# Gated chunkwise linear attention followed by two local-attention transformer layers

A Trainium2 kernel in raw Bass, and a series of changes to it. Each change is traced through the code, then its result is given.

The kernel handles four sequences of 1024 tokens as two pairs; within a pair two units run interleaved through eight chunks of 128 tokens. Every engine walks the same `ORDER` of stages, and each step adds one to that engine's counter semaphore for the unit, so a wait names a step and a chunk through `Done.value`. The sync engine loads `xin[u]` and `tab[u]` (32 on `x_in[u]` per chunk) and copies keys and values into `prevK` and `prevV` (32 on `kv_kept[l][u]` per chunk), while the scalar engine stores `xo[u]` (16 on `stored[u]`). `wait_before` guards buffer reuse against the previous chunk and is skipped in a pair's first chunk. Many views, `QT`, `QmT`, `qkraw` and `qkT` among them, share the buffer `mid[u]`.

## The inputs

The reference program's inputs, by name, type and shape:

~~~text
L0_attn_X: float32 [4, 1024, 256]
L0_attn_q1_w: float32 [256, 256]
L0_attn_k1_w: float32 [256, 256]
L0_attn_k2_w: float32 [256, 256]
L0_attn_gw_w: float32 [1, 16]
L0_attn_sw_w: float32 [1, 16]
L0_attn_c_proj_w: float32 [256, 256]
L0_ffn_wqkv: float32 [2, 256, 1536]
L0_ffn_q_scale: float32 [2, 64]
L0_ffn_k_scale: float32 [2, 64]
L0_ffn_wo: float32 [2, 512, 256]
L0_ffn_ln_g: float32 [2, 256]
L0_ffn_ln_b: float32 [2, 256]
L0_ffn_w1: float32 [2, 256, 1364]
L0_ffn_b1: float32 [2, 1364]
L0_ffn_w2: float32 [2, 682, 256]
L0_ffn_b2: float32 [2, 256]
~~~

## The kernel

This version passes the check below. Parts that the changes do not touch are left out, as marked.

~~~python
from contextlib import ExitStack
import concourse.bass as bass
from concourse import mybir
F32 = mybir.dt.float32
ALU = mybir.AluOpType
ACT = mybir.ActivationFunctionType
AX = mybir.AxisListType
P = 128
D = 256
KD = D // P
BATCH, SEQ = 4, 1024
CHUNKS = SEQ // P
UNITS = 2
PAIRS = BATCH // UNITS
LH, LD = 16, 16
LPAD = 32
LT = LH * LPAD // P
LPT = LH // LT
DEPTH = 2
AH, AD = 8, 64
INNER = AH * AD
AT = INNER // P
HID = 682
HT = (HID + P - 1) // P
HLAST = HID - (HT - 1) * P
QK_SCALE = 8.0
SLOT_OF = (0, 2, 1, 3)
MASKED = -1e30
EPS = 1e-5
LAYER_PE = ["hT", "qk", "v", "qkT", "sa", "sb", "pa", "pb", "av", "oT", "wo", "xs", "h2T", "w1g", "w1a", "w2"]
LAYER_ACT = ["hT", "xph", "qk", "sq", "v", "qkT", "ea", "eb", "pa", "oT", "xph2", "h2T", "gelu"]
LAYER_DVE = ["ss", "ss_clip", "t2", "rot", "sc8", "ma", "nba", "mb", "nbb", "pb", "rden", "on", "x",
             "st_a", "st_b", "ln_agg", "ln_eps", "hn", "hid", "x2"]
LAYER_POOL = ["tab", "t1", "rnorm", "kn", "ln_rstd", "xb2"]
def layered(names):
    return [f"{n}{l}" for l in range(DEPTH) for n in names]
PE_STEPS = ["xT", "qT", "kT", "tok", "cum", "s1a", "s1b", "o1", "shift", "s2a", "s2b", "o2", "OT", "cproj"] \
    + layered(LAYER_PE)
ACT_STEPS = ["XT_halo", "XT", "QT", "QmT", "KT", "K2T", "K2tok", "egate", "lnG", "eL", "O1p", "OT"] \
    + layered(LAYER_ACT)
DVE_STEPS = ["ln0_stats", "ln0_agg", "ln0_eps", "X", "Qm", "K2T", "Ktok", "rdot", "rsum", "K2tok", "gsum", "e1", "sig",
             "G", "R", "Lmin", "Lclip", "Gc", "rGc", "u", "A1a", "A1b", "O1", "dS1", "S1", "En", "En0",
             "A2a", "A2b", "O", "dS2", "S2", "lnc_stats", "lnc_agg", "lnc_eps", "lnc", "mid_x",
             "lnz_stats", "lnz_agg", "lnz_eps", "z"] + layered(LAYER_DVE) \
    + ["lnf_stats", "lnf_agg", "lnf_eps", "lnf", "out"]
POOL_STEPS = ["ln0_rstd", "gdot", "Vu", "acc", "lnc_rstd", "lnz_rstd"] + layered(LAYER_POOL) + ["lnf_rstd"]
LAYER_STAGES = ["h", "qk", "v", "rot", "qkT", "sa", "sb", "pa", "pb", "av", "oT", "wo", "xs", "h2T",
                "w1g", "w1a", "w2"]
STAGES = [(s, None) for s in ("load", "ln0", "xT", "qT", "kT", "tok", "cum", "s1a", "s1b", "o1", "shift",
                              "s2a", "s2b", "o2", "OT", "cproj")] \
    + [(s, l) for l in range(DEPTH) for s in LAYER_STAGES] + [("out", None)]
ORDER = [(s, l, u) for s, l in STAGES for u in range(UNITS)]
class Done:
    def __init__(self, sems, steps):
        assert len(set(steps)) == len(steps)
        self.sems, self.steps, self.at = sems, steps, {n: i + 1 for i, n in enumerate(steps)}
    def value(self, step, chunk):
        return chunk * len(self.steps) + self.at[step]
def build(nc, x, xpos, q1T, k1T, k2T, gw, sw, cT, wqkv, qs, ks, wo, lg, lb, w1, b1, w2, b2, out):
    with ExitStack() as ctx:
        def sb(name, *shape):
            return ctx.enter_context(nc.sbuf_tensor(name, [P, *shape], F32))
        def sem(name):
            return ctx.enter_context(nc.semaphore(name))
        ident, shift, last, tri, ones = (sb(n, P) for n in ("ident", "shift", "last", "tri", "ones"))
        band = sb("band", 2 * P)
        heads = sb("heads", LPT * LD)
# ... lines 68 to 81 left out
        def per_unit(name, *shape):
            return [sb(f"{name}{u}", *shape) for u in range(UNITS)]
        xin, x1, X = per_unit("xin", D), per_unit("x1", D), per_unit("X", D)
        tab, tabl = per_unit("tab", 4, AD), per_unit("tabl", 4, AD)
        XT = per_unit("XT", KD, P + 1)
# ... lines 87 to 107 left out
        QT = [m[:, 0:516].rearrange("p (t n) -> p t n", t=LT) for m in mid]
        QmT = [m[:, 516:1032].rearrange("p (t n) -> p t n", t=LT) for m in mid]
        KT = [m[:, 1032:1544].rearrange("p (t n) -> p t n", t=LT) for m in mid]
        K2T = [m[:, 1544:2056].rearrange("p (t n) -> p t n", t=LT) for m in mid]
        qkraw = [m[:, 0:1024] for m in mid]
        qkrot = [m[:, 1024:2048] for m in mid]
        qkT = [m[:, 0:1024].rearrange("p (s t n) -> p s t n", s=2, t=AT) for m in mid]
        on = [m[:, 1024:1536] for m in mid]
        oT = [m[:, 1536:2048].rearrange("p (t n) -> p t n", t=AT) for m in mid]
        slA = [ctx.enter_context(nc.psum_tensor(f"slA{u}", [P, 1024], F32)) for u in range(UNITS)]
        slB = [ctx.enter_context(nc.psum_tensor(f"slB{u}", [P, 1024], F32)) for u in range(UNITS)]
        pe_done = Done([sem(f"pe_done{u}") for u in range(UNITS)], PE_STEPS)
        act_done = Done([sem(f"act_done{u}") for u in range(UNITS)], ACT_STEPS)
        dve_done = Done([sem(f"dve_done{u}") for u in range(UNITS)], DVE_STEPS)
        pool_done = Done([sem(f"pool_done{u}") for u in range(UNITS)], POOL_STEPS)
        x_in = [sem(f"x_in{u}") for u in range(UNITS)]
        kv_kept = [[sem(f"kv_kept{l}_{u}") for u in range(UNITS)] for l in range(DEPTH)]
        stored = [sem(f"stored{u}") for u in range(UNITS)]
        w_first, w_rest, stage_in, padded, made, made2 = (sem(n) for n in (
            "w_first", "w_rest", "stage_in", "padded", "made", "made2"))
        class Prog:
            def __init__(self, eng, done):
                self.eng, self.done, self.n = eng, done, [0] * UNITS
            def start(self, chunk, first):
                self.chunk, self.first, self.n = chunk, first, [0] * UNITS
            def wait(self, done, u, step):
                self.eng.wait_ge(done.sems[u], done.value(step, self.chunk))
            def wait_before(self, done, u, step):
                if not self.first:
                    self.eng.wait_ge(done.sems[u], done.value(step, self.chunk) - len(done.steps))
            def inc(self, u, step):
                assert self.done.steps[self.n[u]] == step, (self.done.steps[self.n[u]], step)
                self.n[u] += 1
                return self.done.sems[u], 1
        def walk(eng, prog, stage):
            with eng.Fori(0, PAIRS) as pair:
                for u in range(UNITS):
                    eng.wait_ge(stored[u], pair * CHUNKS * 16)
                prog.start(pair * CHUNKS, True)
                prog.pair, prog.c = pair, 0
                for s, l, u in ORDER:
                    stage(s, l, u)
                with eng.Fori(1, CHUNKS) as c:
                    prog.start(pair * CHUNKS + c, False)
                    prog.pair, prog.c = pair, c
                    for s, l, u in ORDER:
                        stage(s, l, u)
        block = ctx.enter_context(nc.Block())
        @block.sync
        def _(sp):
            def load(dst, src, s):
                sp.dma_start(dst, src).then_inc(s, 16)
            for i, w in enumerate((q1T, k1T, k2T)):
                load(big[0][:, 512 * i:512 * i + 512].rearrange("p (k n) -> p k n", k=KD),
                     w.rearrange("(k p) n -> p k n", p=P), stage_in)
            load(gwb[:, :], gw.partition_broadcast(P), w_first)
            load(swb[:, :], sw.partition_broadcast(P), w_first)
            load(cw[:, :, :], cT.rearrange("(k p) n -> p k n", p=P), w_first)
            for l in range(DEPTH):
                load(wqkv_s[l][:, :, :], wqkv[l].rearrange("(k p) n -> p k n", p=P), w_rest)
                load(wo_s[l][:, :, :], wo[l].rearrange("(k p) n -> p k n", p=P), w_rest)
                load(w1_s[l][:, :, :], w1[l].rearrange("(k p) n -> p k n", p=P), w_rest)
                load(w2_s[l][:, 0:HT - 1, :], w2[l, 0:(HT - 1) * P].rearrange("(k p) n -> p k n", p=P), w_rest)
                load(w2_s[l][0:HLAST, HT - 1, :], w2[l, (HT - 1) * P:HID], w_rest)
                for i, s in ((0, qs), (2, ks)):
                    row = s[l].rearrange("(a n) -> a n", a=1)
                    half = AD // 2
                    load(scales[l][:, i, :], row.partition_broadcast(P), w_rest)
                    load(scales[l][:, i + 1, 0:half], row[:, half:AD].partition_broadcast(P), w_rest)
                    load(scales[l][:, i + 1, half:AD], row[:, 0:half].partition_broadcast(P), w_rest)
                load(b2b[l][:, :], b2[l].rearrange("(a n) -> a n", a=1).partition_broadcast(P), w_rest)
                with nc.allow_non_contiguous_dma("bias columns, once"):
                    load(lgc[l][:, :], lg[l].rearrange("(k p) -> p k", p=P), w_rest)
                    load(lbc[l][:, :], lb[l].rearrange("(k p) -> p k", p=P), w_rest)
                    for dst, o in ((b1a, 0), (b1g, HID)):
                        load(dst[l][:, 0:HT - 1], b1[l, o:o + (HT - 1) * P].rearrange("(k p) -> p k", p=P), w_rest)
                        load(dst[l][0:HLAST, HT - 1:HT],
                             b1[l, o + (HT - 1) * P:o + HID].rearrange("(p k) -> p k", k=1), w_rest)
            prog = Prog(sp, None)
            def stage(s, l, u):
                if s == "load":
                    prog.wait_before(dve_done, u, "mid_x")
                    prog.wait_before(pool_done, u, f"tab{DEPTH - 1}")
                    row = (prog.pair * UNITS + u) * SEQ + prog.c * P
                    sp.dma_start(xin[u][:, :], x[bass.ds(row, P), :]).then_inc(x_in[u], 16)
                    sp.dma_start(tab[u][:, :, :].rearrange("p a n -> p (a n)"),
                                 xpos[bass.ds(prog.c * P, P), :]).then_inc(x_in[u], 16)
                if s == "oT":
                    prog.wait(pe_done, u, f"av{l}")
                    sp.dma_start(prevK[l][u][:, :, :], qkT[u][:, 1, :, :]).then_inc(kv_kept[l][u], 16)
                    sp.dma_start(prevV[l][u][:, :], vcur[u][:, :]).then_inc(kv_kept[l][u], 16)
            walk(sp, prog, stage)
            for u in range(UNITS):
                sp.wait_ge(stored[u], PAIRS * CHUNKS * 16)
                for l in range(DEPTH):
                    sp.wait_ge(kv_kept[l][u], PAIRS * CHUNKS * 32)
        @block.gpsimd
        def _(pool):
            g = nc.gpsimd
            for t, v in ((ident, 0.0), (shift, 0.0), (last, 0.0), (tri, 1.0), (ones, 1.0), (band, 0.0),
                         (row0, 1.0), (zero, 0.0), (mhalf, -0.5), (heads, 1.0)):
                g.memset(t[:, :], v).then_inc(made, 1)
            for t in (*Ktok, *K2tok, q1w, k1w, k2w):
                g.memset(t[:], 0.0).then_inc(made, 1)
            pool.wait_ge(made, 10 + 2 * UNITS + 3)
            def sel(t, pattern, base, mult, op, fill):
                g.affine_select(out=t, in_=t, pattern=pattern, base=base, channel_multiplier=mult,
                                compare_op=op, fill=fill).then_inc(made2, 1)
# ... lines 216 to 223 left out
            sel(hv, [[-LPAD, LPT], [0, LD]], 0, 1, ALU.is_ge, 0.0)
            pool.wait_ge(made2, 8)
            sel(hv, [[LPAD, LPT], [0, LD]], LPAD - 1, -1, ALU.is_ge, 0.0)
            pool.wait_ge(w_first, 16 * 3)
            pool.wait_ge(w_rest, 16 * 2 * 18)
            prog = Prog(pool, pool_done)
            W, WB, I = prog.wait, prog.wait_before, prog.inc
            def rstd_of(u, name):
                W(dve_done, u, name + "_eps")
                g.tensor_tensor(rstd[u][:, :], ve[u][:, :], mhalf[:, 0:1], ALU.pow).then_inc(*I(u, name + "_rstd"))
            def stage(s, l, u):
                if s == "ln0":
                    rstd_of(u, "ln0")
                elif s == "tok":
                    W(dve_done, u, "X")
                    g.tensor_tensor(scr2[u][:, :].rearrange("p (h d) -> p h d", h=LH),
                                    X[u][:, :].rearrange("p (h d) -> p h d", h=LH),
                                    gwb[:, None, :].to_broadcast([P, LH, LD]), ALU.mult).then_inc(*I(u, "gdot"))
                elif s == "cum":
                    W(dve_done, u, "u")
                    g.tensor_tensor(Vu[u][:, :].rearrange("p (h d) -> p h d", h=LH),
                                    X[u][:, :].rearrange("p (h d) -> p h d", h=LH),
                                    uu[u][:, :, None].to_broadcast([P, LH, LD]), ALU.mult).then_inc(*I(u, "Vu"))
                    prev = zero[:, 0:LH] if prog.first else acc[u][:, :]
                    g.tensor_tensor(acc[u][:, :], prev, logG[u][:, :], ALU.add).then_inc(*I(u, "acc"))
                elif s == "cproj":
                    rstd_of(u, "lnc")
                    rstd_of(u, "lnz")
                elif s == "h":
                    pool.wait_ge(x_in[u], (prog.chunk + 1) * 32)
                    g.tensor_tensor(tabl[u][:, :, :], tab[u][:, :, :], scales[l][:, :, :],
                                    ALU.mult).then_inc(*I(u, f"tab{l}"))
                elif s == "rot":
                    W(pool_done, u, f"tab{l}")
                    W(act_done, u, f"qk{l}")
                    g.tensor_tensor(qkrot[u].rearrange("p (s h d) -> p s h d", s=2, h=AH),
                                    qkraw[u].rearrange("p (s h d) -> p s h d", s=2, h=AH),
                                    tabl[u][:, 0:4:2, None, :].to_broadcast([P, 2, AH, AD]),
                                    ALU.mult).then_inc(*I(u, f"t1{l}"))
                    W(dve_done, u, f"ss_clip{l}")
                    g.tensor_tensor(rnorm[u][:, :], ssq[u][:, :], mhalf[:, :], ALU.pow).then_inc(*I(u, f"rnorm{l}"))
                    W(pool_done, u, f"rnorm{l}")
                    W(dve_done, u, f"rot{l}")
                    k = qkrot[u][:, INNER:2 * INNER].rearrange("p (h d) -> p h d", h=AH)
                    g.tensor_tensor(k, k, rnorm[u][:, AH:2 * AH, None].to_broadcast([P, AH, AD]),
                                    ALU.mult).then_inc(*I(u, f"kn{l}"))
                elif s == "xs":
                    W(dve_done, u, f"ln_eps{l}")
                    g.tensor_tensor(rstd[u][:, :], ve[u][:, :], mhalf[:, 0:1], ALU.pow).then_inc(*I(u, f"ln_rstd{l}"))
                elif s == "w1g":
                    W(act_done, u, f"xph2{l}")
                    W(dve_done, u, f"hn{l}")
                    g.tensor_tensor(X[u][:, :], X[u][:, :], b2b[l][:, :], ALU.add).then_inc(*I(u, f"xb2{l}"))
                elif s == "out":
                    rstd_of(u, "lnf")
            walk(pool, prog, stage)
        @block.scalar
        def _(act):
            def A(out_, in_, func, **kw):
                return nc.scalar.activation(out_, in_, func, **kw)
            act.wait_ge(stage_in, 48)
            act.wait_ge(made, 10 + 2 * UNITS + 3)
            for i, w in enumerate((q1w, k1w, k2w)):
                A(w[:, :, :, 0:LD], big[0][:, 512 * i:512 * i + 512].rearrange("p (k h d) -> p k h d", k=KD, h=LH),
                  ACT.Copy).then_inc(padded, 1)
            act.wait_ge(padded, 3)
            act.wait_ge(made2, 9)
            act.wait_ge(w_rest, 16 * 2 * 18)
            prog = Prog(act, act_done)
            W, WB, I = prog.wait, prog.wait_before, prog.inc
            def stage(s, l, u):
                if s == "ln0":
                    WB(pe_done, u, "tok")
                    halo = zero[:, 0:KD, None] if prog.first else XT[u][:, :, P:P + 1]
                    A(XT[u][:, :, 0:1], halo, ACT.Copy).then_inc(*I(u, "XT_halo"))
                elif s == "xT":
                    W(pe_done, u, "xT")
                    W(act_done, u, "XT_halo")
                    A(XT[u][:, :, 1:P + 1], slA[u][:, 0:D].rearrange("p (k n) -> p k n", k=KD),
                      ACT.Copy).then_inc(*I(u, "XT"))
                elif s == "qT":
                    W(pe_done, u, "qT")
                    q = slB[u][:, :].rearrange("p (t n) -> p t n", t=LT)[:, :, 0:P + 1]
                    A(QT[u], q, ACT.Copy).then_inc(*I(u, "QT"))
                    A(QmT[u], q, ACT.Copy, scale=-1.0 / LD ** 0.5).then_inc(*I(u, "QmT"))
                elif s == "kT":
                    W(pe_done, u, "kT")
                    A(KT[u], slA[u][:, 0:512].rearrange("p (t n) -> p t n", t=LT), ACT.Copy).then_inc(*I(u, "KT"))
                    A(K2T[u], slA[u][:, 512:1024].rearrange("p (t n) -> p t n", t=LT), ACT.Tanh,
                      scale=0.01 / D ** 0.5).then_inc(*I(u, "K2T"))
                elif s == "tok":
                    W(pe_done, u, "tok")
                    A(K2tok[u][:, :, 0:LD], slB[u][:, 512:512 + D].rearrange("p (h d) -> p h d", h=LH), ACT.Tanh,
                      scale=0.01 / D ** 0.5).then_inc(*I(u, "K2tok"))
                    W(dve_done, u, "gsum")
# ... lines 319 to 335 left out
                elif s == "qk":
                    W(pe_done, u, f"qk{l}")
                    if l:
                        act.wait_ge(kv_kept[l - 1][u], (prog.chunk + 1) * 32)
                    A(qkraw[u], slA[u][:, :], ACT.Copy).then_inc(*I(u, f"qk{l}"))
                    A(big[u][:, 0:1024], slA[u][:, :], ACT.Square).then_inc(*I(u, f"sq{l}"))
                elif s == "v":
                    W(pe_done, u, f"v{l}")
                    if l:
                        act.wait_ge(kv_kept[l - 1][u], (prog.chunk + 1) * 32)
                    elif not prog.first:
                        act.wait_ge(kv_kept[DEPTH - 1][u], prog.chunk * 32)
                    A(vcur[u][:, :], slB[u][:, 0:INNER], ACT.Copy).then_inc(*I(u, f"v{l}"))
                elif s == "qkT":
                    W(pe_done, u, f"qkT{l}")
                    A(qkT[u].rearrange("p s t n -> p (s t n)"), slA[u][:, :], ACT.Copy).then_inc(*I(u, f"qkT{l}"))
                elif s in ("pa", "pb") or s in ("sa", "sb"):
                    if s in ("sa", "sb"):
# ... lines 354 to 366 left out
                elif s == "oT":
                    W(pe_done, u, f"oT{l}")
                    A(oT[u].rearrange("p t n -> p (t n)"), slB[u][:, 0:INNER], ACT.Copy).then_inc(*I(u, f"oT{l}"))
                elif s == "xs":
                    W(pe_done, u, f"xs{l}")
# ... lines 372 to 385 left out
                elif s == "out":
                    W(dve_done, u, "out")
                    row = (prog.pair * UNITS + u) * SEQ + prog.c * P
                    act.dma_start(out[bass.ds(row, P), :], xo[u][:, :]).then_inc(stored[u], 16)
            walk(act, prog, stage)
        @block.tensor
        def _(pe):
# ... lines 393 to 398 left out
            W, WB, I = prog.wait, prog.wait_before, prog.inc
            def scores(u, slot, k_rows, q_rows, q0, groups):
                for t in range(LT):
                    for i, g in enumerate(groups):
                        r = g * LPAD
                        ins = mm(slot[u][:, (i * LT + t) * P:(i * LT + t + 1) * P], k_rows[u][r:r + LPAD, t, :],
                                 q_rows[u][r:r + LPAD, t, q0:q0 + P], start=True, stop=True)
                return ins
# ... lines 407 to 423 left out
            def stage(s, l, u):
                A, B = slA[u], slB[u]
                if s == "xT":
                    W(dve_done, u, "X")
                    WB(dve_done, u, f"hid{DEPTH - 1}")
                    for k in range(KD):
                        ins = tr(A[:, k * P:(k + 1) * P], X[u][:, k * P:(k + 1) * P], ident[:, :])
                    ins.then_inc(*I(u, "xT"))
                elif s == "qT":
                    W(act_done, u, "XT")
                    WB(dve_done, u, f"x2{DEPTH - 1}")
                    for t in range(LT):
                        for k in range(KD):
                            ins = mm(B[:, t * 256:t * 256 + P + 1],
                                     q1w[:, k, t * LPT:(t + 1) * LPT, :].rearrange("p h d -> p (h d)"),
                                     XT[u][:, k, :], start=k == 0, stop=k == KD - 1)
                    ins.then_inc(*I(u, "qT"))
                elif s == "kT":
                    for i, (w, c0) in enumerate(((k1w, 1), (k2w, 0))):
                        for t in range(LT):
                            for k in range(KD):
                                ins = mm(A[:, 512 * i + t * P:512 * i + (t + 1) * P],
                                         w[:, k, t * LPT:(t + 1) * LPT, :].rearrange("p h d -> p (h d)"),
                                         XT[u][:, k, c0:c0 + P], start=k == 0, stop=k == KD - 1)
                    ins.then_inc(*I(u, "kT"))
                elif s == "tok":
                    W(dve_done, u, "Qm")
# ... lines 451 to 521 left out
                elif s == "qkT":
                    W(pool_done, u, f"kn{l}")
                    W(act_done, u, f"sq{l}")
                    for i in range(2 * AT):
                        ins = tr(A[:, i * P:(i + 1) * P], qkrot[u][:, i * P:(i + 1) * P], ident[:, :])
                    ins.then_inc(*I(u, f"qkT{l}"))
                elif s in ("sa", "sb"):
                    if s == "sa":
                        W(act_done, u, f"qkT{l}")
                        if not prog.first:
                            pe.wait_ge(kv_kept[l][u], prog.chunk * 32)
                    else:
                        W(act_done, u, f"v{l}")
# ... lines 535 to 556 left out
                elif s == "av":
                    W(act_done, u, f"pa{l}")
                    W(dve_done, u, f"pb{l}")
                    for h in range(AH):
# ... lines 561 to 564 left out
                        ins = mm(o, big[u][:, 256 * h + P:256 * h + 256], vcur[u][:, h * AD:(h + 1) * AD],
                                 start=prog.first, stop=True)
                    ins.then_inc(*I(u, f"av{l}"))
                elif s == "oT":
                    W(dve_done, u, f"on{l}")
                    for t in range(AT):
                        ins = tr(B[:, t * P:(t + 1) * P], on[u][:, t * P:(t + 1) * P], ident[:, :])
                    ins.then_inc(*I(u, f"oT{l}"))
                elif s == "wo":
                    W(act_done, u, f"oT{l}")
# ... lines 575 to 607 left out
        def _(dve):
            v = nc.vector
            dve.wait_ge(made2, 9)
            dve.wait_ge(padded, 3)
            dve.wait_ge(w_first, 16 * 3)
            dve.wait_ge(w_rest, 16 * 2 * 18)
            prog = Prog(dve, dve_done)
            W, WB, I = prog.wait, prog.wait_before, prog.inc
            def heads_of(t, n):
                return t.rearrange("p (h d) -> p h d", h=n)
            def settle(u):
                v.memset(carry[u][:, :], 0.0)
            def ln_stats(u, src, name):
                v.bn_stats(st6[u][:, 0, :], src).then_inc(*I(u, name + "_stats"))
                W(dve_done, u, name + "_stats")
                settle(u)
                v.bn_aggr(mv[u][:, :], st6[u][:, 0, :]).then_inc(*I(u, name + "_agg"))
                W(dve_done, u, name + "_agg")
                v.tensor_scalar(ve[u][:, :], mv[u][:, 1:2], EPS, None, ALU.add).then_inc(*I(u, name + "_eps"))
            def ln_apply(u, dst, src, name, step):
                W(dve_done, u, name + "_eps")
                W(pool_done, u, name + "_rstd")
                v.tensor_scalar(dst, src, mv[u][:, 0:1], rstd[u][:, 0:1], ALU.subtract,
                                ALU.mult).then_inc(*I(u, step))
            def masked(u, slot, half, step):
                v.tensor_tensor(big[u][:, 1024 * half:1024 * half + 1024].rearrange("p (h n) -> p h n", h=8),
                                slot[u][:, :].rearrange("p (h n) -> p h n", h=8),
                                tri[:, None, :].to_broadcast([P, 8, P]), ALU.mult).then_inc(*I(u, step))
            def grow_state(u, state, n):
                ds = slA[u][:, 512:768].rearrange("p (t n) -> p t n", t=LT)
                hm = heads[:, None, :].to_broadcast([P, LT, LPT * LD])
                tmp = scr[u][:, :].rearrange("p (t n) -> p t n", t=LT)
                v.tensor_tensor(tmp, ds, hm, ALU.mult).then_inc(*I(u, f"dS{n}"))
                W(dve_done, u, f"dS{n}")
                if prog.first:
                    v.tensor_copy(state[u][:, :, :], tmp).then_inc(*I(u, f"S{n}"))
                else:
                    v.tensor_tensor(state[u][:, :, :], state[u][:, :, :], tmp, ALU.add).then_inc(*I(u, f"S{n}"))
            def stage(s, l, u):
                A, B = slA[u], slB[u]
                if s == "ln0":
                    dve.wait_ge(x_in[u], (prog.chunk + 1) * 32)
                    WB(dve_done, u, "lnf")
                    WB(act_done, u, f"gelu{DEPTH - 1}")
                    ln_stats(u, xin[u][:, :], "ln0")
                    ln_apply(u, X[u][:, :], xin[u][:, :], "ln0", "X")
                elif s == "qT":
                    W(act_done, u, "QmT")
                    q = B[:, :].rearrange("p (t n) -> p t n", t=LT)[:, :, 0:P + 1]
                    v.scalar_tensor_tensor(QmT[u], q, -0.02 / LD ** 0.5, QmT[u], ALU.mult,
                                           ALU.max).then_inc(*I(u, "Qm"))
                elif s == "kT":
                    W(act_done, u, "K2T")
                    k2 = K2T[u]
                    v.tensor_scalar(k2, k2, 0.5, 0.5, ALU.mult, ALU.add).then_inc(*I(u, "K2T"))
                elif s == "tok":
                    W(pe_done, u, "tok")
# ... lines 665 to 669 left out
                    v.tensor_reduce(zz[u][:, LH:2 * LH], heads_of(scr[u][:, :], LH), AX.X,
                                    ALU.add).then_inc(*I(u, "rsum"))
                    W(act_done, u, "K2tok")
                    k2 = K2tok[u][:, :, 0:LD]
                    v.tensor_scalar(k2, k2, 0.5, 0.5, ALU.mult, ALU.add).then_inc(*I(u, "K2tok"))
                    W(pool_done, u, "gdot")
                    v.tensor_reduce(zz[u][:, 0:LH], heads_of(scr2[u][:, :], LH), AX.X,
                                    ALU.add).then_inc(*I(u, "gsum"))
                    W(act_done, u, "egate")
                    v.tensor_scalar(ez[u][:, :], ez[u][:, :], 1.0, None, ALU.add).then_inc(*I(u, "e1"))
                    W(dve_done, u, "e1")
                    v.reciprocal(sig[u][:, :], ez[u][:, :]).then_inc(*I(u, "sig"))
                    W(dve_done, u, "sig")
                    v.tensor_scalar(gr[u][:, 0:LH], sig[u][:, 0:LH], 1e-6, None, ALU.max).then_inc(*I(u, "G"))
                    v.tensor_tensor(gr[u][:, LH:2 * LH], zz[u][:, LH:2 * LH], sig[u][:, LH:2 * LH],
                                    ALU.mult).then_inc(*I(u, "R"))
                elif s == "cum":
                    W(pe_done, u, "cum")
                    v.tensor_scalar(lc[u][:, :], A[:, 0:LH], 30.0, None, ALU.min).then_inc(*I(u, "Lmin"))
                    W(dve_done, u, "Lmin")
                    v.tensor_scalar(lc[u][:, :], lc[u][:, :], -30.0, None, ALU.max).then_inc(*I(u, "Lclip"))
                    W(act_done, u, "eL")
                    v.tensor_scalar(gc[u][:, :], gc[u][:, :], 1e-6, None, ALU.add).then_inc(*I(u, "Gc"))
                    W(dve_done, u, "Gc")
                    v.reciprocal(rgc[u][:, :], gc[u][:, :]).then_inc(*I(u, "rGc"))
# ... lines 695 to 702 left out
                elif s == "o1":
                    W(pe_done, u, "o1")
                    v.tensor_tensor(heads_of(O1[u][:, :], LH), heads_of(A[:, 0:D], LH),
                                    gc[u][:, :, None].to_broadcast([P, LH, LD]), ALU.mult).then_inc(*I(u, "O1"))
                    grow_state(u, S1, 1)
                elif s == "shift":
# ... lines 709 to 716 left out
                elif s == "s2b":
                    W(pe_done, u, "s2b")
                    masked(u, slB, 1, "A2b")
                elif s == "o2":
                    W(pe_done, u, "o2")
                    v.tensor_tensor(En[u][:, :], A[:, 0:D], O1[u][:, :], ALU.add).then_inc(*I(u, "O"))
                    grow_state(u, S2, 2)
                elif s == "cproj":
                    W(pe_done, u, "cproj")
                    ln_stats(u, A[:, 0:D], "lnc")
                    ln_apply(u, scr[u][:, :], A[:, 0:D], "lnc", "lnc")
                    W(dve_done, u, "lnc")
                    v.tensor_tensor(x1[u][:, :], scr[u][:, :], xin[u][:, :], ALU.add).then_inc(*I(u, "mid_x"))
                    W(dve_done, u, "mid_x")
                    ln_stats(u, x1[u][:, :], "lnz")
                    ln_apply(u, X[u][:, :], x1[u][:, :], "lnz", "z")
                elif s == "rot":
                    W(act_done, u, f"sq{l}")
                    v.tensor_reduce(ssq[u][:, :], heads_of(big[u][:, 0:1024], 2 * AH), AX.X,
                                    ALU.add).then_inc(*I(u, f"ss{l}"))
                    W(dve_done, u, f"ss{l}")
                    v.tensor_scalar(ssq[u][:, :], ssq[u][:, :], 1e-24, None, ALU.max).then_inc(*I(u, f"ss_clip{l}"))
                    W(pool_done, u, f"tab{l}")
                    raw = qkraw[u].rearrange("p (s h a d) -> p s h a d", s=2, h=AH, a=2)
                    t2 = big[u][:, 1024:2048].rearrange("p (s h a d) -> p s h a d", s=2, h=AH, a=2)
                    half = AD // 2
# ... lines 743 to 748 left out
                    W(pool_done, u, f"t1{l}")
                    v.tensor_tensor(qkrot[u], qkrot[u], big[u][:, 1024:2048], ALU.add).then_inc(*I(u, f"rot{l}"))
                    W(pool_done, u, f"rnorm{l}")
                    v.tensor_scalar(sc8[u][:, :], rnorm[u][:, 0:AH], QK_SCALE, None,
# ... lines 753 to 773 left out
                elif s == "av":
# ... lines 775 to 777 left out
                    v.tensor_tensor(heads_of(on[u], AH), heads_of(A[:, 0:INNER], AH),
                                    rden[u][:, :, None].to_broadcast([P, AH, AD]), ALU.mult).then_inc(*I(u, f"on{l}"))
                elif s == "wo":
                    W(pe_done, u, f"wo{l}")
                    W(act_done, u, f"xph{l}")
                    v.tensor_tensor(X[u][:, :], X[u][:, :], A[:, 0:D], ALU.add).then_inc(*I(u, f"x{l}"))
                elif s == "xs":
                    W(pe_done, u, f"xs{l}")
# ... lines 786 to 791 left out
                    W(dve_done, u, f"ln_agg{l}")
                    v.tensor_scalar(ve[u][:, :], mv[u][:, 1:2], EPS, None, ALU.add).then_inc(*I(u, f"ln_eps{l}"))
                    W(pool_done, u, f"ln_rstd{l}")
                    v.tensor_scalar(hn[u][:, 0:P], X[u][:, 0:P], mv[u][:, 0:1], rstd[u][:, 0:1],
# ... lines 796 to 804 left out
                                                     A[0:m, j * P:(j + 1) * P], b1a[l][0:m, j:j + 1],
                                                     big[u][0:m, j * P:(j + 1) * P], ALU.add, ALU.mult)
                    ins.then_inc(*I(u, f"hid{l}"))
                elif s == "w2":
                    W(pe_done, u, f"w2{l}")
                    W(pool_done, u, f"xb2{l}")
                    v.tensor_tensor(X[u][:, :], X[u][:, :], B[:, 0:D], ALU.add).then_inc(*I(u, f"x2{l}"))
                elif s == "out":
                    W(dve_done, u, f"x2{DEPTH - 1}")
                    ln_stats(u, X[u][:, :], "lnf")
                    ln_apply(u, scr[u][:, :], X[u][:, :], "lnf", "lnf")
                    W(dve_done, u, "lnf")
                    dve.wait_ge(stored[u], prog.chunk * 16)
                    v.tensor_tensor(xo[u][:, :], scr[u][:, :], x1[u][:, :], ALU.add).then_inc(*I(u, "out"))
            walk(dve, prog, stage)
def kernel(**inputs):
    import numpy as _np
    import concourse.bacc as _bacc
    from concourse import mybir as _mybir
    from concourse.bass_utils import run_bass_kernel_spmd as _run
    nc = _bacc.Bacc("TRN2", target_bir_lowering=False, num_devices=1)
    half_idx = _np.arange(0, AD, 2, dtype=_np.float64)
    t = _np.arange(SEQ, dtype=_np.float64)
    inv_freq = (1.0 / 10000.0 ** (half_idx / AD)).astype(_np.float32).astype(_np.float64)
    freqs = (t[:, None] * inv_freq[None, :]).astype(_np.float32).astype(_np.float64)
    freqs = _np.concatenate([freqs, freqs], axis=-1)
    base = (half_idx + 0.4 * AD) / (1.4 * AD)
    scale = base[None, :] ** ((t - SEQ // 2) / 64.0)[:, None]
    scale = _np.concatenate([scale, scale], axis=-1)
    sign = _np.concatenate([-_np.ones(AD // 2), _np.ones(AD // 2)])
    cos, sin = _np.cos(freqs), _np.sin(freqs) * sign
    xpos = _np.concatenate([cos * scale, sin * scale, cos / scale, sin / scale], axis=-1).astype(_np.float32)
    def arr(name):
        return _np.ascontiguousarray(inputs[name])
    data = {
        "x": arr("L0_attn_X").reshape(BATCH * SEQ, D), "xpos": xpos,
        "q1T": _np.ascontiguousarray(arr("L0_attn_q1_w").T), "k1T": _np.ascontiguousarray(arr("L0_attn_k1_w").T),
        "k2T": _np.ascontiguousarray(arr("L0_attn_k2_w").T),
        "gw": arr("L0_attn_gw_w"), "sw": arr("L0_attn_sw_w"),
        "cT": _np.ascontiguousarray(arr("L0_attn_c_proj_w").T),
        "wqkv": arr("L0_ffn_wqkv"), "qs": arr("L0_ffn_q_scale"), "ks": arr("L0_ffn_k_scale"),
        "wo": arr("L0_ffn_wo"), "lg": arr("L0_ffn_ln_g"), "lb": arr("L0_ffn_ln_b"),
        "w1": arr("L0_ffn_w1"), "b1": arr("L0_ffn_b1"), "w2": arr("L0_ffn_w2"), "b2": arr("L0_ffn_b2"),
    }
    args = [nc.dram_tensor(n, a.shape, _mybir.dt.from_np(a.dtype), kind="ExternalInput").ap()
            for n, a in data.items()]
    args.append(nc.dram_tensor("out", (BATCH * SEQ, D), F32, kind="ExternalOutput").ap())
    build(nc, *args)
    r = _run(nc, [data], core_ids=[0])
    return r.results[0]["out"].reshape(BATCH, SEQ, D)
~~~

## The check

Each version is built for the chip and then run in the instruction-level simulator with its race detector on. The run must end, and the outputs must be finite and agree with the reference within bounds. A version can fail by a data race (a PSUM bank conflict among them), a semaphore race, a deadlock, NaN or inf, wrong values, a read of memory that it has not written, or a refusal by the build. The simulator fills memory that was never written with NaN and refuses most reads of bytes that still belong to an earlier tile.

## Change 1, to the kernel above

~~~diff
--- before.py
+++ after.py
@@ -141,8 +141,6 @@
                 return self.done.sems[u], 1
         def walk(eng, prog, stage):
             with eng.Fori(0, PAIRS) as pair:
-                for u in range(UNITS):
-                    eng.wait_ge(stored[u], pair * CHUNKS * 16)
                 prog.start(pair * CHUNKS, True)
                 prog.pair, prog.c = pair, 0
                 for s, l, u in ORDER:
~~~

The change deletes the waits on `stored[u]` with which `walk` opens each pair on every engine. Two things are to be checked: whether every first-chunk write of the second pair, for which `wait_before` is skipped, still comes after the previous pair's last reads, the loads into `xin` and `tab` included, and whether `xo[u]` is still rewritten only after its store has finished.

For the second pair's first chunk `prog.chunk` is 8 and `wait_before` does nothing. On the sync engine its `load` follows `prog.wait(pe_done, u, f"av{l}")` of chunk 7, layer 1. PE's `av1` waited for `pb1`, step 71 of `DVE_STEPS` against 37 for `mid_x`, and ahead of `pb1` the vector engine's `rot` waited for Pool's `tab1`. So `xin` and `tab` have been read.

Chunk 8's `ln0` waits for `x_in[u]` at 288. Those loads follow chunk 7's `prevK` and `prevV` copies on the same 16 DMA engines, and the Trainium skill ("DMA: Bandwidth & Descriptors") lets a completion increment land only after that engine's earlier writes, which frees `mid[u]` and `vcur[u]`. Chunk 7's `x21` waited for PE's last step `w21` and for `xb21`, behind `xph21`; `lnf` waited for Pool's last step. PE's `xT` waits for chunk 8's `X`, behind all of these. The scalar engine's `XT_halo` follows its own wait for chunk 7's `out`, which is behind `x21` and so behind PE's `tok`.

`xo[u]` is rewritten after `dve.wait_ge(stored[u], prog.chunk * 16)`, which has no first-chunk exception: at chunk 8 it asks for 128, eight complete stores.

Verdict: it passes the check.

Result: the version passed the check.

## Change 2, to the kernel above

~~~diff
--- before.py
+++ after.py
@@ -646,7 +646,7 @@
             def stage(s, l, u):
                 A, B = slA[u], slB[u]
                 if s == "ln0":
-                    dve.wait_ge(x_in[u], (prog.chunk + 1) * 32)
+                    dve.wait_ge(x_in[u], (prog.chunk + 1) * 16)
                     WB(dve_done, u, "lnf")
                     WB(act_done, u, f"gelu{DEPTH - 1}")
                     ln_stats(u, xin[u][:, :], "ln0")
~~~

The change lowers the value of `x_in[u]` for which the vector engine waits at `ln0` from 32 to 16 per chunk. Two things are to be checked: whether `x_in[u]` at `(prog.chunk + 1) * 16` means that this chunk's `xin[u]` has landed in every chunk, and whether the pool engine's unchanged wait on `x_in[u]` still covers its read of `tab[u]`.

In `load` the sync engine issues two DMAs per unit and chunk, into `xin[u]` and into `tab[u]`. Both end in `.then_inc(x_in[u], 16)`, and no wait stands between them. In chunk 0 the vector engine now asks for 16 of the 32 that arrive.

The Trainium skill ("DMA: Bandwidth & Descriptors") states that a DMA's 16 is built from increments of engines that finish independently, and that two DMAs in flight on one semaphore fill each other's count. Ten from `xin` and six from `tab` make 16 while rows of `xin[u]` are still missing, and `bn_stats` then reads them. The very first wait therefore does not identify the load it is meant for. A second fault follows in chunk 1: its value 32 is reached by chunk 0's two loads alone. Chunk 0's wait runs earlier, so the ambiguity is met first.

Pool still waits for `(prog.chunk + 1) * 32`, both loads in full, so its read of `tab[u]` is covered. That wait does not hold back the vector engine, whose wait remains a race.

Verdict: it fails with a semaphore race.

Result: the version failed with a semaphore race.

~~~text
SemaphoreRace: DVE (I-2914) waits for semaphore $108 x_in0 >= 16, which can be met by SP (I-113) (incremented it to 16) and also by SP (I-114) (incremented it to 32): on hardware the wait may pass after either.
~~~

## Change 3, to the kernel above

~~~diff
--- before.py
+++ after.py
@@ -52,7 +52,6 @@
 ORDER = [(s, l, u) for s, l in STAGES for u in range(UNITS)]
 class Done:
     def __init__(self, sems, steps):
-        assert len(set(steps)) == len(steps)
         self.sems, self.steps, self.at = sems, steps, {n: i + 1 for i, n in enumerate(steps)}
     def value(self, step, chunk):
         return chunk * len(self.steps) + self.at[step]
@@ -186,7 +185,7 @@
             prog = Prog(sp, None)
             def stage(s, l, u):
                 if s == "load":
-                    prog.wait_before(dve_done, u, "mid_x")
+                    prog.wait_before(dve_done, u, "x1")
                     prog.wait_before(pool_done, u, f"tab{DEPTH - 1}")
                     row = (prog.pair * UNITS + u) * SEQ + prog.c * P
                     sp.dma_start(xin[u][:, :], x[bass.ds(row, P), :]).then_inc(x_in[u], 16)
~~~

The change removes the uniqueness assertion from `Done` and makes the sync engine's `load` wait on the step named `x1` in place of `mid_x`. Two things are to be checked: whether every step list still names each step once, and whether the step that `x1` resolves to in `DVE_STEPS` exists and comes no earlier than the last read of `xin[u]`.

The deleted line only compares `len(set(steps))` with `len(steps)`, and the diff edits none of the four lists. `DVE_STEPS` has 86 entries. Its opening part holds `mid_x` at position 37 and no `x1`; `layered` turns the entry `"x"` into `x0` and `x1`, and `"x2"` into `x20` and `x21`. Each name still occurs once, so `at` has one position per step.

`x1` is layer 1's residual add in stage `wo`, position 74. The last read of `xin[u]` is the add counted as `mid_x`, position 37 of the same in-order count. In a later chunk c, `wait_before` asks for `(c-1) * 86 + 74`, which includes `mid_x` of chunk c-1. In a pair's first chunk it is skipped, and the `stored[u]` wait that opens the pair takes its place.

The later step closes no circle. `x1` of chunk c-1 waits for that chunk's `wo1` and `xph1`, and the sync engine's copies for chunk c-1 precede `load` of chunk c in its program. The load starts later, with the same data and counts.

Verdict: it passes the check.

Result: the version passed the check.

## Change 4, to the kernel above

~~~diff
--- before.py
+++ after.py
@@ -199,8 +199,6 @@
             walk(sp, prog, stage)
             for u in range(UNITS):
                 sp.wait_ge(stored[u], PAIRS * CHUNKS * 16)
-                for l in range(DEPTH):
-                    sp.wait_ge(kv_kept[l][u], PAIRS * CHUNKS * 32)
         @block.gpsimd
         def _(pool):
             g = nc.gpsimd
~~~

The change removes the sync engine's closing waits on `kv_kept[l][u]` and keeps those on `stored[u]`. Two things are to be checked: whether the last chunk's copies into `prevK` and `prevV` need no wait beyond those left on other engines before the kernel ends, and whether the remaining `stored[u]` wait covers every write to `out`.

Each chunk's stage `oT` issues two copies per layer and unit, 16 each on `kv_kept[l][u]`, so 16 chunks bring each of these semaphores to 512. For layer 0 the scalar engine's `qk` with `l` = 1 waits for `(prog.chunk + 1) * 32`, in chunk 15 the full 512. For layer 1 the waits serve the following chunk: PE's `sa` and the scalar engine's `v` with `l` = 0 ask for `prog.chunk * 32`, which is 480 in chunk 15. Chunk 15 has no successor, and no later `load` follows its copies. The closing lines that asked for `PAIRS * CHUNKS * 32` = 512 are deleted, so both units' last 32 on layer 1's semaphore have no engine ordered behind them when the program ends.

`stored[u]` is awaited at `PAIRS * CHUNKS * 16` = 256, sixteen stores of 16, so every write to `out` is covered. That does not order the copies: the stores are issued by the scalar engine, the copies by the sync engine, and no wait makes the last store's issue follow that of the last copies.

No value in `out` depends on these last copies. The fault is the increments left unordered at the end, a semaphore race under the check.

Verdict: it fails with a semaphore race.

Result: the version failed with a semaphore race.

~~~text
SemaphoreRace: The program ends on core 0 but no engine of the core is ordered after these semaphore increments. Wait for each on core 0 before the program ends (a plain Pool drain also waits for Pool's own DMAs):
  semaphore $112 kv_kept1_0: SP (I-197) (incremented it to 496), SP (I-198) (incremented it to 512)
  semaphore $113 kv_kept1_1: SP (I-200) (incremented it to 496), SP (I-201) (incremented it to 512)
~~~

## Change 5, on top of change 3

~~~diff
--- before.py
+++ after.py
@@ -40,7 +40,7 @@
     + layered(LAYER_ACT)
 DVE_STEPS = ["ln0_stats", "ln0_agg", "ln0_eps", "X", "Qm", "K2T", "Ktok", "rdot", "rsum", "K2tok", "gsum", "e1", "sig",
              "G", "R", "Lmin", "Lclip", "Gc", "rGc", "u", "A1a", "A1b", "O1", "dS1", "S1", "En", "En0",
-             "A2a", "A2b", "O", "dS2", "S2", "lnc_stats", "lnc_agg", "lnc_eps", "lnc", "mid_x",
+             "A2a", "A2b", "O", "dS2", "S2", "lnc_stats", "lnc_agg", "lnc_eps", "lnc", "x1",
              "lnz_stats", "lnz_agg", "lnz_eps", "z"] + layered(LAYER_DVE) \
     + ["lnf_stats", "lnf_agg", "lnf_eps", "lnf", "out"]
 POOL_STEPS = ["ln0_rstd", "gdot", "Vu", "acc", "lnc_rstd", "lnz_rstd"] + layered(LAYER_POOL) + ["lnf_rstd"]
@@ -198,8 +198,6 @@
             walk(sp, prog, stage)
             for u in range(UNITS):
                 sp.wait_ge(stored[u], PAIRS * CHUNKS * 16)
-                for l in range(DEPTH):
-                    sp.wait_ge(kv_kept[l][u], PAIRS * CHUNKS * 32)
         @block.gpsimd
         def _(pool):
             g = nc.gpsimd
@@ -725,8 +723,8 @@
                     ln_stats(u, A[:, 0:D], "lnc")
                     ln_apply(u, scr[u][:, :], A[:, 0:D], "lnc", "lnc")
                     W(dve_done, u, "lnc")
-                    v.tensor_tensor(x1[u][:, :], scr[u][:, :], xin[u][:, :], ALU.add).then_inc(*I(u, "mid_x"))
-                    W(dve_done, u, "mid_x")
+                    v.tensor_tensor(x1[u][:, :], scr[u][:, :], xin[u][:, :], ALU.add).then_inc(*I(u, "x1"))
+                    W(dve_done, u, "x1")
                     ln_stats(u, x1[u][:, :], "lnz")
                     ln_apply(u, X[u][:, :], x1[u][:, :], "lnz", "z")
                 elif s == "rot":
~~~

The change renames the vector step `mid_x` to `x1` in `DVE_STEPS` and at its use, and removes the closing waits on `kv_kept`. Two things are to be checked: whether the value `Done` gives for `x1`, beside the name `layered` generates, is reached before the vector engine waits for it, and whether the last `prevK` and `prevV` copies need no closing wait.

After the rename `DVE_STEPS` holds `x1` twice: at position 37, and at 74, where `layered` makes `x1` from `"x"` for layer 1. `Done` builds `at` as a dictionary over the list, so the later entry wins and `at["x1"]` is 74. The version it starts from no longer asserts uniqueness, and `inc` compares only the next list entry, which is `x1` in both places.

In chunk 0, `cproj` of unit 0, the add into `x1[u]` brings `dve_done[0]` to 37. The next line, `W(dve_done, u, "x1")`, waits for 74. The 37 missing increments belong to vector instructions behind this wait on the same in-order queue, so the engine waits for itself. Pool's `rstd_of(u, "lnz")` needs `lnz_eps`, 40. PE cannot pass `av0`, which needs `pb0`, 51, and the sync engine waits for `av0` before its copies. Unit 1's `cproj` is queued behind unit 0's. This is a deadlock.

The deleted closing waits are a second fault: the last 32 on `kv_kept[1][u]` lose their final wait. It concerns the program's end, which is never reached.

Verdict: it deadlocks.

Result: the version deadlocked.

~~~text
DeadlockException: Deadlock detected!
simulate(): machine quiescent with 25 timeline(s) still parked — deadlock:
  core 0 I-130: parked on SemWait { wait: SyncWait { sync_type: semaphore, id: 100, ant_name: Some("pe_done0"), wait_mode: sem_ge_reg, wait_value: None, wait_reg: Some("SP_tmp_127") }, receive_overhead_ns: 0 }
  core 0 I-1476: parked on DeviceAcquire { device: Engine { engine: PE, component: WAIT_STAGE }, role: OTHER, parts: DeviceParts { mask: 65535, mode: 0 } }
  core 0 I-1476: parked on SemWait { wait: SyncWait { sync_type: semaphore, id: 104, ant_name: Some("dve_done0"), wait_mode: sem_ge_reg, wait_value: None, wait_reg: Some("PE_tmp_1473") }, receive_overhead_ns: 29 }
  core 0 I-1477: parked on DeviceAcquire { device: Engine { engine: PE, component: WAIT_STAGE }, role: OTHER, parts: DeviceParts { mask: 65535, mode: 0 } }
[cut]
~~~
